# A change to a kernel

A Trainium2 kernel in raw Bass. Each change is traced through the code before it is run; then its result is given, and at the end why.

## The inputs

From the reference program:

~~~python
kernel_name = 'mk_xattn_ffn_d1_seqx_r8_a8bc39'
~~~

The reference program's inputs, by name, type and shape:

~~~text
x: float32 [8, 128, 256]
ctx_2048: float32 [8, 128, 256]
L0_xattn_Wh: float32 [2, 128, 128]
L0_xattn_wg_w: float32 [256, 256]
L0_xattn_wo_w: float32 [256, 256]
L0_xattn_gn_gamma: float32 [256]
L0_xattn_gn_beta: float32 [256]
L0_ffn_gate_w: float32 [64, 256]
L0_ffn_w_gate_up: float32 [64, 352, 256]
L0_ffn_w_down: float32 [64, 256, 176]
L0_ffn_ws_gate_up: float32 [704, 256]
L0_ffn_ws_down: float32 [256, 352]
~~~

## The kernel

This version passes the check below. Parts that the changes do not touch are left out, as marked.

~~~python
import numpy as np
import concourse.bass as bass
from concourse import mybir
from contextlib import ExitStack
B, S, D = 8, 128, 256
N = B * S
H, HD = 2, 128
KD = D // 128
E, F, TOPK = 64, 176, 6
SF = 2 * F
FC = 88
LN_EPS, GN_EPS, TOP_EPS = 1e-5, 1e-3, 1e-20
MAXE = N // 128
BLK = MAXE + 1
# ... lines 15 to 34 stand in the diff
        def sb(name, shape, dt=f32):
            return ctx.enter_context(nc.sbuf_tensor(name, shape, dt))
        def sem(name):
            return ctx.enter_context(nc.semaphore(name))
        X = sb("X", [128, B, D])
        CT = sb("CT", [128, H, N])
        XN = sb("XN", [128, B, D])
# ... lines 42 to 55 stand in the diff
        WSG = sb("WSG", [128, KD, 2 * SF])
        WSD = sb("WSD", [FC, SF // FC, D])
        GAM = sb("GAM", [128, KD])
        BET = sb("BET", [128, KD])
        CST = sb("CST", [128, 512])
        IDN, TRI, MASK = CST[:, 0:128], CST[:, 128:256], CST[:, 256:512]
# ... lines 62 to 76 stand in the diff
        RS1 = sb("RS1", [128, B])
        STG = sb("STG", [128, B, 6])
# ... lines 79 to 87 left out
        ZG = sb("ZG", [128, 2, KD, 128])
        ZT = sb("ZT", [128, 2, KD, 128])
# ... lines 90 to 92 left out
        TOP = sb("TOP", [128, 8])
        IDX = sb("IDX", [128, 8], u32)
        IDF = sb("IDF", [128, 2, 8])
        TS = sb("TS", [128, 1])
# ... lines 97 to 102 stand in the diff
        MS = sb("MS", [128, B + 1, E])
        WARM = sb("WARM", [128, 1])
        SEX = sb("SEX", [128, SF])
        SSG = sb("SSG", [128, SF])
        SAC = sb("SAC", [128, SF])
        SACT = sb("SACT", [FC, SF // FC, 128])
        OVF = sb("OVF", [128, COLS])
        PRE = sb("PRE", [128, COLS])
# ... lines 111 to 131 stand in the diff
        s_const, s_init = sem("s_const"), sem("s_init")
        s_wt, s_wtc, s_ww, s_wwc, s_p, s_pc, s_v, s_vc, s_xn, s_xt, s_xta, s_xtd = (
            sem(n) for n in ("s_wt", "s_wtc", "s_ww", "s_wwc", "s_p", "s_pc", "s_v", "s_vc", "s_xn", "s_xt", "s_xta", "s_xtd"))
        s_sc, s_a, s_wr, s_wrc, s_o = (sem(n) for n in ("s_sc", "s_a", "s_wr", "s_wrc", "s_o"))
        s_zt, s_zg, s_z, s_wo, s_x2, s_h, s_ht, s_htc = (
            sem(n) for n in ("s_zt", "s_zg", "s_z", "s_wo", "s_x2", "s_h", "s_ht", "s_htc"))
        s_lg, s_nm, s_ex, s_m, s_rk, s_slot = (sem(n) for n in ("s_lg", "s_nm", "s_ex", "s_m", "s_rk", "s_slot"))
        s_sgu, s_sex, s_sact, s_st, s_stc, s_sd, s_shc = (
            sem(n) for n in ("s_sgu", "s_sex", "s_sact", "s_st", "s_stc", "s_sd", "s_shc"))
# ... lines 141 to 160 stand in the diff
        def _(sp):
            def x_in(half):
                sp.dma_start(X[:, 4 * half:4 * half + 4, :], x[:, 4 * half:4 * half + 4, :]).then_inc(ld[f"x{half}"], 16)
# ... lines 164 to 170 stand in the diff
            x_in(1)
            ctx_in(1)
            sp.dma_start(CST[:, 128:512], cst[:, 128:512]).then_inc(ld["cst"], 16)
            sp.dma_start(WGT[:], wg).then_inc(ld["wg"], 16)
            sp.dma_start(WOT[:], wo).then_inc(ld["wo"], 16)
            sp.dma_start(GAM[:], gam).then_inc(ld["gb"], 16)
            sp.dma_start(BET[:], bet).then_inc(ld["gb"], 16)
# ... lines 178 to 198 stand in the diff
                sp.wait_ge(s_w[u % GRP], i * (32 * U // GRP) + 32 * (u // GRP))
# ... lines 200 to 226 stand in the diff
            sp.wait_ge(s_lrow, 16)
            with sp.Fori(1, E // U) as i:
                for u in range(U):
                    load_next(i, u, i * U + u)
            with sp.Fori(E // U, TILES // U + 1) as i:
                for g in range(0, U, GRP):
                    with sp.If(i * U + (g - 3) < T):
                        for u in range(g, g + GRP):
                            with sp.If(i * U + (u - 3) < T):
                                e = sp.value_load(LROW[0:1, bass.ds(i * (2 * U) + (2 * u + 1), 1)], min_val=0, max_val=E - 1)
                                load_next(i, u, e)
# ... lines 238 to 251 stand in the diff
            nc.gpsimd.iota(PM64[:], [[0, 1]], base=-E, channel_multiplier=1,
                           allow_small_or_imprecise_dtypes=True).then_inc(s_init, 1)
            pool.wait_ge(s_init, 3)
            nc.gpsimd.tensor_scalar(PMIN[:], PM64[:], float(E), float(E), ALU.add, ALU.min).then_inc(s_const, 1)
# ... lines 256 to 265 left out
            for i in range(B + 2):
# ... lines 267 to 269 left out
                for j in range(TOPK):
                    if j == 2 and i == 2:
                        group_scale(3)
                    if j == 2 and i < B:
# ... lines 274 to 315 stand in the diff
                        with pool.If(i * U + g < T):
                            for u in range(g, g + GRP):
                                with pool.If(i * U + u < T):
                                    step(i, u)
# ... lines 320 to 326 stand in the diff
            pool.dma_start(out[0:N, :], acc1[0:N, :], accum_op=ALU.add, max_dma_last_dim=8192).then_inc(s_fin, 16)
            pool.wait_ge(s_fin, 16)
        @block.scalar
        def _(act):
            def product(j):
                act.wait_ge(s_p, j + 1)
                nc.scalar.copy(PT[:, j % 2, (j // 2) * HALF:(j // 2 + 1) * HALF], PS[:, P_BANK[j], :]).then_inc(s_pc, 1)
# ... lines 334 to 345 left out
            def affine(b):
                act.wait_ge(s_zt, b + 1)
                ge(act, s_z, b - 1)
                for k in range(KD):
                    last = nc.scalar.activation(ZG[:, b % 2, k, :], PS[:, ZB, k * 128:(k + 1) * 128], ACT.Identity,
# ... lines 351 to 359 stand in the diff
            value(1)
            for j in range(2, 4):
                product(j)
            for g in range(2):
                act.wait_ge(s_xt, g + 1)
                nc.scalar.copy(XNT[:, :, g * 256:(g + 1) * 256],
                               PS[:, X_BANK[g], :].rearrange("p (k n) -> p k n", k=KD)).then_inc(s_xta, 1)
# ... lines 367 to 374 left out
            for i in range(STEPS):
# ... lines 376 to 385 left out
                if 0 <= i - 5 < B:
                    s = i - 5
                    act.wait_ge(s_sd, s + 1)
                    nc.scalar.copy(SH[:, s, :], PS[:, SDB, 0:D]).then_inc(s_shc, 1)
                if 0 <= i - 1 < B:
                    r = i - 1
                    act.wait_ge(s_nm, r + 1)
# ... lines 393 to 398 stand in the diff
                    s = i - 3
                    act.wait_ge(s_sgu, s + 1)
                    ge(act, s_sact, s)
                    nc.scalar.activation(SEX[:], PS[:, GATE, 0:SF], ACT.Tanh, scale=0.5).then_inc(s_sex, 1)
# ... lines 403 to 408 left out
                if i == 0:
                    normalise(2)
# ... lines 411 to 457 stand in the diff
            count = [0]
            def tick(ins):
                count[0] += 1
                ins.then_inc(s_dve, 1)
                return count[0]
            def need(n):
                dve.wait_ge(s_dve, n)
            def link(ins):
                need(tick(ins))
            v = nc.vector
            def x_stats(half):
                c = slice(4 * half, 4 * half + 4)
                dve.wait_ge(ld[f"x{half}"], 16)
                for b in range(4 * half, 4 * half + 4):
                    n = tick(v.bn_stats(ST1[:, b, :], X[:, b, :]))
                need(n)
                for b in range(4 * half, 4 * half + 4):
# ... lines 475 to 480 stand in the diff
                dve.wait_ge(s_r1, half + 1)
                for b in range(4 * half, 4 * half + 4):
                    v.tensor_scalar(XN[:, b, :], X[:, b, :], MV1[:, b, 0:1], RS1[:, b:b + 1],
                                    ALU.subtract, ALU.mult).then_inc(s_xn, 1)
            for g in range(2, 4):
                dve.wait_ge(s_xt, g + 1)
                v.tensor_copy(XNT[:, :, g * 256:(g + 1) * 256],
# ... lines 488 to 498 stand in the diff
                for b in (2 * g, 2 * g + 1):
                    n = tick(v.bn_stats(STG[:, b, :], heads_of(b)))
# ... lines 501 to 509 left out
            def h_rows(b):
# ... lines 511 to 513 left out
            def list_tiles():
                dve.wait_ge(s_cnt, 1)
                link(v.tensor_tensor(OVF[:].rearrange("p (k e) -> p k e", e=E),
                                     PS[:, LOGIT, 0:E].unsqueeze(1).to_broadcast([128, MAXE - 1, E]),
                                     THR[:].rearrange("p (k e) -> p k e", e=E), ALU.is_gt))
                link(v.tensor_tensor_scan(PRE[:], OVF[:], ZERO[:, 0:COLS], 0.0, ALU.add, ALU.add))
                link(v.tensor_scalar(LE[:], PRE[:], PM64[:, 0:1], 0.0, ALU.is_le, ALU.add, accum_out=CNT[:, 0:1]))
                link(v.tensor_tensor(CNT[:], CNT[:], PMIN[:], ALU.add))
# ... lines 522 to 527 stand in the diff
            for i in range(STEPS):
# ... lines 529 to 574 left out
                if r is not None:
# ... lines 576 to 579 left out
                    rt = tick(v.reciprocal(RT[:], TD[:]))
                    need(oh)
# ... lines 582 to 588 stand in the diff
                    group_bias(1)
                if b is not None and s is None:
                    h_rows(b)
                if s is not None:
                    dve.wait_ge(s_sex, s + 1)
                    ssg = tick(v.scalar_tensor_tensor(SSG[:], SEX[:], 1.0, PS[:, GATE, 0:SF], ALU.add, ALU.mult))
                    if b is not None:
                        h_rows(b)
                    need(ssg)
# ... lines 598 to 664 stand in the diff
            mm, tr = nc.tensor.matmul, nc.tensor.transpose
            def x_rows(g):
# ... lines 667 to 669 left out
                for k in range(KD):
                    for b in range(2):
                        last = tr(PS[:, X_BANK[g], (k * 2 + b) * 128:(k * 2 + b + 1) * 128],
# ... lines 673 to 752 left out
            for i in range(STEPS):
# ... lines 754 to 805 left out
                if 0 <= i - 3 < B:
# ... lines 807 to 811 left out
                    for g in range(2):
                        for k in range(KD):
                            last = mm(PS[:, GATE + g, 0:SF], HT[:, k, s * S:(s + 1) * S], WSG[:, k, g * SF:(g + 1) * SF],
                                      start=(k == 0), stop=(k == KD - 1))
                    last.then_inc(s_sgu, 1)
                if 0 <= i - 4 < B:
                    s = i - 4
                    if s == 0:
                        pe.wait_ge(ld["wsd"], 16)
                        pe.wait_ge(s_yn, B)
                    pe.wait_ge(s_stc, s + 1)
                    ge(pe, s_shc, s)
# ... lines 824 to 888 stand in the diff
    gam = (1.0 - 2.0 ** (-5.0 - np.arange(H, dtype=f))).astype(f)
    idx = np.arange(S, dtype=f)
# ... lines 891 to 895 left out
    return np.ascontiguousarray(np.concatenate([np.eye(128, dtype=f), tri, mask_t], axis=1), dtype=f)
def kernel(**inputs):
# ... lines 898 to 901 left out
    arrays = {
# ... lines 903 to 905 left out
        "wg": chunk(a["L0_xattn_wg_w"], 128),
        "wo": chunk(a["L0_xattn_wo_w"], 128),
# ... lines 908 to 915 stand in the diff
    }
    arrays = {k: np.ascontiguousarray(v) for k, v in arrays.items()}
# ... lines 918 to 924 left out
~~~

## The check

Each version is built for the chip and then run in the instruction-level simulator with its race detector on. The run must end, and the outputs must be finite and agree with the reference within bounds. A version can fail by a data race, a semaphore race, a deadlock, NaN or inf, wrong values, a read of memory that it has not written, or a refusal by the build. The simulator fills memory that was never written with NaN and refuses most reads of bytes that still belong to an earlier tile.

## Change 1, to the kernel above

~~~diff
--- before.py
+++ after.py
@@ -15,20 +15,25 @@
 COLS = (MAXE - 1) * E
 EXTRA = (N * TOPK) // 128
 TILES = E + EXTRA
+ROW = 272
+F1, F2 = 128, F - 128
+WROW = KD * 2 * F + D
 R = 16
 U = R
 GRP = 8
-LOOK_ID, LOOK_G, LOOK_R = 6, 5, 3
-XR = 4
+XR = 8
+YR = 8
+LOOK_X, LOOK_G, LOOK_R = XR - 1, 5, 3
+ZROWS = 8
 STEPS = B + 5
 P_BANK, V_BANK, SCORE = (2, 3, 6, 7), (4, 5, 0, 2), (3, 6)
 X_BANK, W_BANK = (0, 1, 0, 1), (0, 3, 0, 3)
 HALF = 4 * S
-def program(nc, x, ctxT, Wh, wg, wo, gam, bet, gw, wgu, wdn, wsg, wsd, cst, out):
+def program(nc, x, ctxT, Wh, wg, wo, gam, bet, gw, wa, wb, wsg, wsd, cst, out):
     f32, i32, u32 = mybir.dt.float32, mybir.dt.int32, mybir.dt.uint32
     ALU, ACT, AX = mybir.AluOpType, mybir.ActivationFunctionType, mybir.AxisListType
-    tbl = nc.dram_tensor("slot_table", [BLK * 128, E, 2], i32).ap()
-    hbuf = nc.dram_tensor("h_rows", [N + 128, D], f32).ap()
+    xs = nc.dram_tensor("x_slots", [E * N, ROW], f32).ap()
+    xm = xs[0:128 * E, :].rearrange("(r e) c -> r e c", e=E)
     acc1 = nc.dram_tensor("acc_odd", [N + 128, D], f32).ap()
     lst_d = nc.dram_tensor("tile_list", [128, 2], i32).ap()
     with ExitStack() as ctx:
@@ -42,14 +47,16 @@
         XNT = sb("XNT", [128, KD, N])
         PT = sb("PT", [128, H, N])
         HN = sb("HN", [128, B, D])
-        V = sb("V", [128, H, B, HD])
+        VXG = sb("VXG", [128, XR * ROW])
+        V = VXG[:, 0:H * B * HD].rearrange("p (h b e) -> p h b e", h=H, b=B)
+        XG = VXG[:, :].rearrange("p (g c) -> p g c", g=XR)
+        XP = sb("XP", [128, 2, TOPK, ROW])
         HT = CT
         WR = XN[:, :, :].rearrange("p b d -> p (b d)").rearrange("p (k n) -> p k n", k=KD)
         SH = XNT[:, :, :].rearrange("p k n -> p (k n)").rearrange("p (b d) -> p b d", b=B)
         YN = PT[:, :, :].rearrange("p h n -> p (h n)").rearrange("p (b d) -> p b d", b=B)
-        WH = sb("WH", [128, H, HD])
-        WHT = sb("WHT", [128, H, HD])
-        WW = sb("WW", [128, H, HD])
+        WH3 = sb("WH3", [128, 3 * H * HD])
+        WH, WHT, WW = (WH3[:, j * H * HD:(j + 1) * H * HD].rearrange("p (h e) -> p h e", h=H) for j in range(3))
         WGT = sb("WGT", [128, KD, D])
         WOT = sb("WOT", [128, KD, D])
         GWT = sb("GWT", [128, KD, E])
@@ -62,15 +69,17 @@
         ONE = sb("ONE", [128, 128])
         IOE = sb("IOE", [128, E])
         THR = sb("THR", [128, COLS])
+        RANKS = sb("RANKS", [128, BLK * E])
+        SPARE = sb("SPARE", [128, 3])
         PM64 = sb("PM64", [128, 1])
         PMIN = sb("PMIN", [128, 1])
         ZERO = sb("ZERO", [128, 512])
-        INIT = sb("INIT", [128, E, 2], i32)
-        PAY = sb("PAY", [128, B, TOPK, 2], i32)
+        PID = sb("PID", [128, TOPK], i32)
         SLOT = sb("SLOT", [128, B, TOPK], i32)
-        AT = sb("AT", [128, H, S])
-        AT0 = sb("AT0", [128, H, S])
-        AT1 = sb("AT1", [128, H, S])
+        ATB = sb("ATB", [128, 3 * H * S])
+        AT, AT0, AT1 = (ATB[:, j * H * S:(j + 1) * H * S].rearrange("p (h s) -> p h s", h=H) for j in range(3))
+        VAL = ATB[:, 0:BLK * E]
+        DMP = WH3[:, 0:BLK * E]
         NHALF = sb("NHALF", [128, 1])
         ST1 = sb("ST1", [128, B, 6])
         MV1 = sb("MV1", [128, B, 2])
@@ -97,6 +106,7 @@
         TD = sb("TD", [128, 1])
         RT = sb("RT", [128, 1])
         OH = sb("OH", [128, 2, TOPK, E])
+        XI = OH[:, :, :, :].rearrange("p n j e -> p (n j e)")[:, 0:BLK * E]
         SEL = sb("SEL", [128, TOPK, E])
         RK = sb("RK", [128, TOPK])
         M = sb("M", [128, 2, E])
@@ -111,21 +121,18 @@
         LE = sb("LE", [128, COLS])
         CNT = sb("CNT", [128, 1])
         LST = sb("LST", [128, 2], i32)
+        XIR = sb("XIR", [128, U], i32)
         TT = sb("TT", [1, 1], i32)
         LROW = sb("LROW", [1, 256], i32)
-        TBL = V[:, :, :, :].rearrange("p h b e -> p (h b e)")[:, 0:BLK * E * 2].bitcast(i32)
-        IDR = sb("IDR", [128, U, 2], i32)
-        XG, YS = YN[:, 0:XR, :], YN[:, XR:XR + 4, :]
-        f32r = mybir.dt.float32r
-        XTH = sb("XTH", [128, 2, KD, 128], f32r)
-        XTL = sb("XTL", [128, 2, KD, 128], f32r)
-        WGH = sb("WGH", [128, 2, 2 * SF], f32r)
-        WGL = sb("WGL", [128, 2, 2 * SF], f32r)
+        IDR = sb("IDR", [128, U], i32)
+        YS = YN
+        XT = sb("XT", [128, 2, KD, 128])
         SG = sb("SG", [128, 2, F])
         AC = sb("AC", [128, 2, F])
-        ATT = sb("ATT", [FC, 2, 2, 128])
-        WGU = sb("WGU", [128, R * 2 * SF])
-        WDN = sb("WDN", [FC, R * 2 * D])
+        ATT = sb("ATT", [128, 2, 2, 128])
+        WA = sb("WA", [128, R * WROW])
+        WB = sb("WB", [F2, R * D])
+        ZROW = WA[:, (R - 3) * WROW:(R - 3) * WROW + ZROWS * ROW]
         RANK, ZB, WO, STB, LOGIT, GATE, UP, SDB = range(8)
         PS = ctx.enter_context(nc.psum_tensor("PS", [128, 8, 512], f32))
         ld = {n: sem("ld_" + n) for n in ("ctx0", "ctx1", "wh", "x0", "x1", "idn", "cst", "wg", "wo", "gb", "gw", "wsg", "wsd")}
@@ -141,20 +148,26 @@
         s_v1, s_r1, s_vg, s_rg, s_nb, s_yn, s_v2, s_r2 = (
             sem(n) for n in ("s_v1", "s_r1", "s_vg", "s_rg", "s_nb", "s_yn", "s_v2", "s_r2"))
         s_cnt, s_list, s_lstd, s_lrow = sem("s_cnt"), sem("s_list"), sem("s_lstd"), sem("s_lrow")
-        s_tsc, s_tbl, s_tbl_more, s_hst, s_ost = sem("s_tsc"), sem("s_tbl"), sem("s_tbl_more"), sem("s_hst"), sem("s_ost")
+        s_tsc, s_xp, s_ost = [sem("s_tsc0"), sem("s_tsc1")], sem("s_xp"), sem("s_ost")
+        s_xi, s_xinit = sem("s_xi"), sem("s_xinit")
         s_dve = sem("s_dve")
         s_w = [sem(f"s_w{u}") for u in range(GRP)]
         s_g = [sem(f"s_g{u}") for u in range(XR)]
+        s_og = [sem(f"s_og{u}") for u in range(XR)]
         s_acc = [sem(f"s_acc{u}") for u in range(2)]
-        s_id, s_xg, s_xgc, s_gu, s_sg, s_act, s_at, s_atc, s_d, s_y = (
-            sem(n) for n in ("m_id", "m_xt", "m_xtc", "m_gu", "m_sg", "m_act", "m_at", "m_atc", "m_d", "m_y"))
-        s_xl, s_wh, s_wl = sem("m_xl"), sem("m_wh"), sem("m_wl")
-        s_fin, s_turn, s_sp = sem("s_fin"), sem("s_turn"), sem("s_sp")
+        s_id, s_xr, s_xt2, s_gu, s_sg, s_act, s_at, s_atc, s_d, s_y = (
+            sem(n) for n in ("m_id", "m_xr", "m_xt", "m_gu", "m_sg", "m_act", "m_at", "m_atc", "m_d", "m_y"))
+        s_fin, s_turn, s_xturn, s_sp = sem("s_fin"), sem("s_turn"), sem("s_xturn"), sem("s_sp")
         s_more = [sem(n) for n in ("more_sp", "more_pool", "more_act", "more_dve", "more_pe")]
         block = ctx.enter_context(nc.Block())
         def ge(eng, s, v):
             if not isinstance(v, int) or v > 0:
                 eng.wait_ge(s, v)
+        def rows_loaded(eng, i, w, late):
+            if late or (isinstance(i, int) and i * U + w >= E):
+                eng.wait_ge(s_og[w % XR], i * (16 * U // XR) + (16 * (w // XR + 1) - 16 * E // XR))
+            else:
+                eng.wait_ge(s_g[w % XR], i * (16 * U // XR) + 16 * (w // XR + 1))
         def heads_of(b):
             return PS[:, 4 + b // 2, (b % 2) * D:(b % 2 + 1) * D]
         @block.sync
@@ -164,7 +177,7 @@
             def ctx_in(half):
                 cols = slice(half * HALF, (half + 1) * HALF)
                 sp.dma_start(CT[:, :, cols], ctxT[:, :, cols]).then_inc(ld[f"ctx{half}"], 16)
-            sp.dma_start(WH[:], Wh).then_inc(ld["wh"], 16)
+            sp.dma_start(WH, Wh).then_inc(ld["wh"], 16)
             sp.dma_start(IDN, cst[:, 0:128]).then_inc(ld["idn"], 16)
             ctx_in(0)
             x_in(0)
@@ -178,21 +191,20 @@
             sp.dma_start(GWT[:], gw).then_inc(ld["gw"], 16)
             sp.dma_start(WSG[:], wsg).then_inc(ld["wsg"], 16)
             sp.dma_start(WSD[:], wsd).then_inc(ld["wsd"], 16)
+            sp.wait_ge(s_xinit, 1)
+            sp.dma_start(xs[0:128 * E, :].rearrange("(p k r) c -> p k (r c)", p=128, r=ZROWS),
+                         ZROW.unsqueeze(1).to_broadcast([128, E // ZROWS, ZROWS * ROW])).then_inc(s_xinit, 16)
             sp.wait_ge(s_const, 1)
-            blocks = "(k p) e c -> p k (e c)"
-            sp.dma_start(tbl.rearrange(blocks, p=128),
-                         INIT[:].rearrange("p e c -> p (e c)").unsqueeze(1).to_broadcast([128, BLK, 2 * E])).then_inc(s_init, 16)
             sp.dma_start(acc1[N:N + 128, :], ZERO[:, 0:D]).then_inc(s_init, 16)
-            sp.dma_start(hbuf[N:N + 128, :], ZERO[:, 0:D]).then_inc(s_init, 16)
             sp.dma_start(out[N:N + 128, :], ZERO[:, 0:D]).then_inc(s_init, 16)
             def shared_out(s):
                 sp.wait_ge(s_shc, s + 1)
                 sp.dma_start(acc1[s * S:(s + 1) * S, :], SH[:, s, :]).then_inc(s_ost, 16)
             def load(u, e):
-                gu, dn = ((wgu[e], wdn[e]) if isinstance(e, int) else
-                          (wgu[bass.ds(e, 1)].rearrange("o p n -> (o p) n"), wdn[bass.ds(e, 1)].rearrange("o p n -> (o p) n")))
-                sp.dma_start(WGU[:, u * 2 * SF:(u + 1) * 2 * SF], gu).then_inc(s_w[u % GRP], 16)
-                sp.dma_start(WDN[:, u * 2 * D:(u + 1) * 2 * D], dn).then_inc(s_w[u % GRP], 16)
+                big, rest = ((wa[e], wb[e]) if isinstance(e, int) else
+                             (wa[bass.ds(e, 1)].rearrange("o p n -> (o p) n"), wb[bass.ds(e, 1)].rearrange("o p n -> (o p) n")))
+                sp.dma_start(WA[:, u * WROW:(u + 1) * WROW], big).then_inc(s_w[u % GRP], 16)
+                sp.dma_start(WB[:, u * D:(u + 1) * D], rest).then_inc(s_w[u % GRP], 16)
             def load_next(i, u, e):
                 sp.wait_ge(s_d, i * U + (u - R + 1))
                 sp.sem_inc(s_sp)
@@ -200,27 +212,21 @@
                 sp.sem_inc(s_sp)
                 load(u, e)
             for t in range(R):
+                if t == R - 3:
+                    sp.wait_ge(s_xinit, 17)
                 ge(sp, s_w[t % GRP], 32 * (t // GRP))
                 load(t, t)
             for i in range(B + 2):
                 if i < B:
                     sp.wait_ge(s_x2, i + 1)
                     sp.dma_start(out[i * S:(i + 1) * S, :], X[:, i, :]).then_inc(s_ost, 16)
-                    sp.wait_ge(s_h, i + 1)
-                    sp.dma_start(hbuf[i * S:(i + 1) * S, :], HN[:, i, :]).then_inc(s_hst, 16)
                 if i >= 5:
                     shared_out(i - 5)
             sp.wait_ge(s_list, 1)
             sp.dma_start(lst_d, LST[:]).then_inc(s_lstd, 16)
             shared_out(B - 3)
-            sp.wait_ge(s_tsc, 16 * TOPK * B)
-            sp.dma_start(TBL[:, 0:2 * E], tbl[0:128].rearrange("p e c -> p (e c)")).then_inc(s_tbl, 16)
-            sp.wait_ge(s_g[0], 16)
             for s in range(B - 2, B):
                 shared_out(s)
-            sp.wait_ge(s_g[XR - 1], 16)
-            sp.dma_start(TBL[:, 2 * E:].rearrange("p (k n) -> p k n", k=BLK - 1),
-                         tbl[128:].rearrange("(k p) e c -> p k (e c)", p=128)).then_inc(s_tbl_more, 16)
             sp.wait_ge(s_lstd, 16)
             sp.dma_start(LROW[:], lst_d.rearrange("(o t) c -> o (t c)", o=1)).then_inc(s_lrow, 16)
             T = sp.value_load(TT[0:1, 0:1], min_val=E, max_val=TILES - 1)
@@ -238,14 +244,20 @@
                         sp.sem_inc(s_more[0])
         @block.gpsimd
         def _(pool):
-            nc.gpsimd.memset(INIT[:], 0).then_inc(s_init, 1)
-            pool.wait_ge(s_init, 1)
-            nc.gpsimd.memset(ZERO[:], 0.0).then_inc(s_init, 1)
-            nc.gpsimd.iota(INIT[:, :, 0], [[0, E]], base=N, channel_multiplier=1)
+            nc.gpsimd.memset(ZERO[:], 0.0).then_inc(s_init, 2)
             nc.gpsimd.memset(ONE[:], 1.0)
             nc.gpsimd.memset(MS[:, 0, :], 0.0)
             nc.gpsimd.memset(NHALF[:], -0.5)
-            nc.gpsimd.iota(PAY[:, :, :, 0], [[S, B], [0, TOPK]], base=0, channel_multiplier=1)
+            nc.gpsimd.memset(XP[:, :, :, D + 2:ROW], 0.0)
+            nc.gpsimd.iota(PID[:], [[0, TOPK]], base=0, channel_multiplier=1)
+            nc.gpsimd.iota(RANKS[:], [[128, BLK], [0, E]], base=0, channel_multiplier=1,
+                           allow_small_or_imprecise_dtypes=True)
+            nc.gpsimd.iota(SPARE[:, 0:1], [[0, 1]], base=N, channel_multiplier=1,
+                           allow_small_or_imprecise_dtypes=True)
+            nc.gpsimd.iota(SPARE[:, 1:2], [[0, 1]], base=-N, channel_multiplier=-1,
+                           allow_small_or_imprecise_dtypes=True)
+            nc.gpsimd.iota(SPARE[:, 2:3], [[0, 1]], base=0, channel_multiplier=E,
+                           allow_small_or_imprecise_dtypes=True)
             nc.gpsimd.iota(IOE[:], [[1, E]], base=0, channel_multiplier=0, allow_small_or_imprecise_dtypes=True)
             nc.gpsimd.iota(THR[:], [[128, MAXE - 1], [0, E]], base=128, channel_multiplier=0,
                            allow_small_or_imprecise_dtypes=True)
@@ -274,42 +286,47 @@
                         pool.wait_ge(s_v2, i + 1)
                         ge(pool, s_h, i)
                         nc.gpsimd.tensor_tensor(RS2[:], VE2[:], NHALF[:], ALU.pow).then_inc(s_r2, 1)
-                    if k == 0 and j == 0:
-                        pool.wait_ge(s_init, 3 + 4 * 16)
                     if 0 <= k:
                         if j == 0:
+                            if k == 0:
+                                pool.wait_ge(s_xinit, 17)
+                            pool.wait_ge(s_xp, k + 1)
                             pool.wait_ge(s_slot, k + 1)
-                        pool.indirect_dma_start(tbl.rearrange("r e c -> (r e) c"),
-                                                bass.IndirectOffsetOnAxis(ap=SLOT[:, k, j:j + 1], axis=0),
-                                                PAY[:, k, j, :], None).then_inc(s_tsc, 16)
-            def gather(g, idr):
-                pool.indirect_dma_start(XG[:, g, :], None, hbuf,
-                                        bass.IndirectOffsetOnAxis(ap=IDR[:, idr, 0:1], axis=0)).then_inc(s_g[g], 16)
+                        pool.indirect_dma_start(xs, bass.IndirectOffsetOnAxis(ap=SLOT[:, k, j:j + 1], axis=0),
+                                                XP[:, k % 2, j, :], None).then_inc(s_tsc[k % 2], 16)
+            def gather(i, w):
+                t = i * U
+                pool.wait_ge(s_xi, t + (w - E + 1))
+                ge(pool, s_act, t + (w - XR + 1))
+                pool.sem_inc(s_turn)
+                pool.indirect_dma_start(XG[:, w % XR, :].bitcast(i32), None, xs.bitcast(i32),
+                                        bass.IndirectOffsetOnAxis(ap=XIR[:, w % U:w % U + 1], axis=0)).then_inc(s_og[w % XR], 16)
             def step(i, u):
                 t = i * U
-                ge(pool, s_id, t + (u + LOOK_G + 1))
-                ge(pool, s_xg, t + (u + LOOK_G - XR + 1))
+                if isinstance(i, int) and i == 0 and u == 0:
+                    pool.wait_ge(s_init, 3 + 2 * 16)
+                    pool.wait_ge(s_ost, 32 * B)
+                if (isinstance(i, int) and t + u + LOOK_G >= E) or (not isinstance(i, int) and late):
+                    gather(i, u + LOOK_G)
+                pool.wait_ge(s_id, t + (u + 1))
                 pool.sem_inc(s_turn)
-                gather((u + LOOK_G) % XR, (u + LOOK_G) % U)
-                if isinstance(i, int) and u == 0:
-                    pool.wait_ge(s_ost, 32 * B)
-                ge(pool, s_y, t + (u + 1))
+                pool.wait_ge(s_y, t + (u + 1))
                 ge(pool, s_acc[u % 2], i * (16 * U // 2) + 16 * (u // 2))
                 pool.sem_inc(s_turn)
                 pool.indirect_dma_start((out, acc1)[u % 2],
-                                        bass.IndirectOffsetOnAxis(ap=IDR[:, u, 0:1], axis=0),
-                                        YS[:, u % 4, :], None, compute_op=ALU.add).then_inc(s_acc[u % 2], 16)
-            pool.wait_ge(s_hst, 16 * B)
-            for t in range(LOOK_G):
-                ge(pool, s_id, t + 1)
-                ge(pool, s_xg, t - XR + 1)
-                gather(t % XR, t)
-            T = pool.value_load(TT[0:1, 0:1], min_val=E, max_val=TILES - 1)
+                                        bass.IndirectOffsetOnAxis(ap=IDR[:, u:u + 1], axis=0),
+                                        YS[:, u % YR, :], None, compute_op=ALU.add).then_inc(s_acc[u % 2], 16)
+            late = False
             for u in range(U):
                 step(0, u)
-            with pool.Fori(1, E // U) as i:
+            with pool.Fori(1, E // U - 1) as i:
                 for u in range(U):
                     step(i, u)
+            for u in range(U):
+                step(E // U - 1, u)
+            late = True
+            pool.wait_ge(s_list, 1)
+            T = pool.value_load(TT[0:1, 0:1], min_val=E, max_val=TILES - 1)
             with pool.Fori(E // U, TILES // U) as i:
                 with pool.If(i * U < T):
                     for g in range(0, U, GRP):
@@ -320,7 +337,7 @@
                             pool.sem_inc(s_more[1])
                     pool.sem_inc(s_more[1])
             for g in range(XR):
-                pool.wait_ge(s_g[g], (T + (LOOK_G + XR - 1 - g)) // XR * 16)
+                pool.wait_ge(s_og[g], ((T + (LOOK_G + XR - 1 - g)) // XR - E // XR) * 16)
             pool.wait_ge(s_acc[0], (T + 1) // 2 * 16)
             pool.wait_ge(s_acc[1], T // 2 * 16)
             pool.sem_inc(s_turn)
@@ -351,9 +368,9 @@
                                                 bias=BET[:, k:k + 1], scale=GAM[:, k:k + 1])
                 last.then_inc(s_zg, 1)
             act.wait_ge(s_wt, 1)
-            nc.scalar.copy(WHT[:], PS[:, 0, 0:256].rearrange("p (h e) -> p h e", h=H)).then_inc(s_wtc, 1)
+            nc.scalar.copy(WHT, PS[:, 0, 0:256].rearrange("p (h e) -> p h e", h=H)).then_inc(s_wtc, 1)
             act.wait_ge(s_ww, 1)
-            nc.scalar.copy(WW[:], PS[:, 1, 0:256].rearrange("p (h e) -> p h e", h=H)).then_inc(s_wwc, 1)
+            nc.scalar.copy(WW, PS[:, 1, 0:256].rearrange("p (h e) -> p h e", h=H)).then_inc(s_wwc, 1)
             for j in range(2):
                 product(j)
             value(0)
@@ -393,6 +410,9 @@
                     ge(act, s_m, r)
                     nc.scalar.activation(EX[:], PS[:, LOGIT, 0:E], ACT.Exp, bias=NM[:, 0:1],
                                          accum_out=ZS[:, 0:1]).then_inc(s_ex, 1)
+                    ge(act, s_tsc[r % 2], 16 * TOPK * (r // 2))
+                    nc.scalar.copy(XP[:, r % 2, :, 0:D],
+                                   HN[:, r, :].unsqueeze(1).to_broadcast([128, TOPK, D])).then_inc(s_xp, 1)
                 if i + 1 < B:
                     affine(i + 1)
                 if 0 <= i - 3 < B:
@@ -411,47 +431,60 @@
                 if i in (2, 3):
                     normalise(2 * i)
                     normalise(2 * i + 1)
-            def rows_in(t, v):
-                ge(act, s_xg, t + (v + 1))
-                ge(act, s_gu, t + (v - 1))
-                nc.scalar.copy(XTH[:, v % 2, :, :],
-                               PS[:, v % 2, 0:256].rearrange("p (k n) -> p k n", k=KD)).then_inc(s_xgc, 1)
-            def weights_high(i, w):
-                act.wait_ge(s_w[w % GRP], i * (32 * U // GRP) + 32 * (w // GRP + 1))
-                ge(act, s_gu, i * U + (w - 1))
-                nc.scalar.copy(WGH[:, w % 2, :], WGU[:, w % R * 2 * SF:(w % R + 1) * 2 * SF]).then_inc(s_wh, 1)
-            def silu(t, v):
-                ge(act, s_gu, t + (v + 1))
-                ge(act, s_act, t + (v - 1))
-                nc.scalar.activation(SG[:, v % 2, :], PS[:, 2 + v % 2, 0:F], ACT.Silu).then_inc(s_sg, 1)
+            def x_load(w, e):
+                rows = xm[:, e, :] if isinstance(e, int) else xm[:, bass.ds(e, 1), :].rearrange("r o c -> r (o c)")
+                act.dma_start(XG[:, w % XR, :], rows).then_inc(s_g[w % XR], 16)
+            def rows_in(t, w):
+                ge(act, s_xr, t + (w + 1))
+                ge(act, s_gu, t + (w - 1))
+                nc.scalar.copy(XT[:, w % 2, :, :],
+                               PS[:, w % 2, 0:256].rearrange("p (k n) -> p k n", k=KD)).then_inc(s_xt2, 1)
+            def silu(t, w):
+                act.wait_ge(s_gu, t + (w + 1))
+                ge(act, s_act, t + (w - 1))
+                nc.scalar.activation(SG[:, w % 2, :], PS[:, 2 + w % 2, 0:F], ACT.Silu).then_inc(s_sg, 1)
             def step(i, u):
                 t = i * U
                 silu(t, u + 1)
-                weights_high(i, u + 3)
-                ge(act, s_d, t + (u + 1))
-                ge(act, s_acc[u % 2], i * (16 * U // 2) + 16 * (u // 2 - 1))
-                nc.scalar.copy(YS[:, u % 4, :], PS[:, 6 + u % 2, 0:D]).then_inc(s_y, 1)
+                w = u + LOOK_X
+                if not isinstance(i, int) or t + w < E:
+                    ge(act, s_act, t + (w - XR + 1))
+                    act.sem_inc(s_xturn)
+                    x_load(w, t + w)
+                finish_step(i, u)
+            def late_step(i, u):
+                silu(i * U, u + 1)
+                finish_step(i, u)
+            def finish_step(i, u):
+                t = i * U
                 rows_in(t, u + LOOK_R)
-            weights_high(0, 0)
-            weights_high(0, 1)
+                act.wait_ge(s_d, t + (u + 1))
+                n = u - YR
+                ge(act, s_acc[n % 2], i * (16 * U // 2) + 16 * (n // 2 + 1))
+                nc.scalar.copy(YS[:, u % YR, :], PS[:, 6 + u % 2, 0:D]).then_inc(s_y, 1)
+            for p in range(2):
+                act.wait_ge(s_tsc[p], 16 * TOPK * B // 2)
+            for w in range(LOOK_X):
+                x_load(w, w)
             rows_in(0, 0)
+            rows_in(0, 1)
             silu(0, 0)
-            weights_high(0, 2)
-            rows_in(0, 1)
             rows_in(0, 2)
+            for u in range(U):
+                step(0, u)
+            with act.Fori(1, E // U - 1) as i:
+                for u in range(U):
+                    step(i, u)
+            for u in range(U):
+                step(E // U - 1, u)
             act.wait_ge(s_list, 1)
             T = act.value_load(TT[0:1, 0:1], min_val=E, max_val=TILES - 1)
-            for u in range(U):
-                step(0, u)
-            with act.Fori(1, E // U) as i:
-                for u in range(U):
-                    step(i, u)
             with act.Fori(E // U, TILES // U) as i:
                 for g in range(0, U, GRP):
                     with act.If(i * U + g < T):
                         for u in range(g, g + GRP):
                             with act.If(i * U + u < T):
-                                step(i, u)
+                                late_step(i, u)
                         act.sem_inc(s_more[2])
         @block.vector
         def _(dve):
@@ -475,6 +508,7 @@
                     n = tick(v.bn_aggr(MV1[:, b, :], ST1[:, b, :]))
                 need(n)
                 v.tensor_scalar(VE1[:, c], MV1[:, c, 1], LN_EPS, None, ALU.add).then_inc(s_v1, 1)
+            v.memset(ZROW, 0.0).then_inc(s_xinit, 1)
             x_stats(0)
             x_stats(1)
             for half in range(2):
@@ -488,11 +522,11 @@
                               PS[:, X_BANK[g], :].rearrange("p (k n) -> p k n", k=KD)).then_inc(s_xtd, 1)
             dve.wait_ge(ld["cst"], 16)
             dve.wait_ge(s_sc, 1)
-            link(v.scalar_tensor_tensor(AT0[:], PS[:, SCORE[0]:SCORE[1] + 1:SCORE[1] - SCORE[0], 0:S],
+            link(v.scalar_tensor_tensor(AT0, PS[:, SCORE[0]:SCORE[1] + 1:SCORE[1] - SCORE[0], 0:S],
                                         float(np.float32(1.0) / np.sqrt(np.float32(HD))),
                                         MASK.rearrange("p (h s) -> p h s", h=H), ALU.mult, ALU.mult))
-            link(v.scalar_tensor_tensor(AT1[:], AT0[:], -1.0, AT0[:], ALU.mult, ALU.max))
-            v.tensor_scalar(AT[:], AT1[:], 1.0, None, ALU.max).then_inc(s_a, 1)
+            link(v.scalar_tensor_tensor(AT1, AT0, -1.0, AT0, ALU.mult, ALU.max))
+            v.tensor_scalar(AT, AT1, 1.0, None, ALU.max).then_inc(s_a, 1)
             def group_stats(g):
                 c = slice(2 * g, 2 * g + 2)
                 dve.wait_ge(s_o, g + 1)
@@ -522,6 +556,22 @@
                 link(v.tensor_copy(LST[:, 0:1], CNT[:]))
                 v.tensor_scalar(TT[:], PRE[0:1, COLS - 1:COLS], float(E), None, ALU.add)
                 v.tensor_scalar(LST[:, 1:2], LST[:, 0:1], E - 1, None, ALU.bitwise_and).then_inc(s_list, 1)
+            def mark_rows():
+                dve.wait_ge(s_cnt, 1)
+                link(v.tensor_tensor(VAL.rearrange("p (k e) -> p k e", e=E),
+                                     PS[:, LOGIT, 0:E].unsqueeze(1).to_broadcast([128, BLK, E]),
+                                     RANKS[:].rearrange("p (k e) -> p k e", e=E), ALU.is_gt))
+                v.tensor_scalar(DMP, VAL, SPARE[:, 1:2], SPARE[:, 0:1], ALU.mult, ALU.add)
+            def overflow_rows(part):
+                if part == 0:
+                    n = tick(v.scalar_tensor_tensor(XI.rearrange("p (k e) -> p k e", e=E),
+                                                    RANKS[:].rearrange("p (k e) -> p k e", e=E), float(E),
+                                                    IOE[:].unsqueeze(1).to_broadcast([128, BLK, E]), ALU.mult, ALU.add))
+                elif part == 1:
+                    n = tick(v.scalar_tensor_tensor(XI, XI, SPARE[:, 2:3], VAL, ALU.subtract, ALU.mult))
+                else:
+                    n = tick(v.tensor_scalar(XI, XI, SPARE[:, 2:3], None, ALU.add))
+                return n
             group_stats(0)
             group_bias(0)
             dve.wait_ge(s_const, 1)
@@ -582,7 +632,9 @@
                     ge(dve, s_rk, r - 1)
                     m = tick(v.tensor_reduce(M[:, r % 2, :], OH[:, r % 2, :, :].rearrange("p j e -> p e j"), AX.X, ALU.add))
                     need(rt)
-                    v.tensor_scalar(PAY[:, r, :, 1].bitcast(f32), TOP[:, 0:TOPK], RT[:, 0:1], None, ALU.mult)
+                    ge(dve, s_tsc[r % 2], 16 * TOPK * (r // 2))
+                    v.tensor_scalar(XP[:, r % 2, :, D + 1], TOP[:, 0:TOPK], RT[:, 0:1], None, ALU.mult)
+                    v.tensor_scalar(XP[:, r % 2, :, D].bitcast(i32), PID[:], r * S, None, ALU.add)
                     need(m)
                     v.tensor_tensor(MS[:, r + 1, :], MS[:, r, :], M[:, r % 2, :], ALU.add).then_inc(s_m, 1)
                 if i == 0:
@@ -598,67 +650,63 @@
                     ge(dve, s_st, s)
                     v.scalar_tensor_tensor(SAC[:], SSG[:], 0.5, PS[:, UP, 0:SF], ALU.mult, ALU.mult).then_inc(s_sact, 1)
                 if k == B - 1:
+                    mark_rows()
                     list_tiles()
-            def entries(t, w, col):
-                v.tensor_copy(IDR[:, w % U, :], TBL[:, bass.ds(col * 2, 2)] if not isinstance(col, int)
-                              else TBL[:, 2 * col:2 * col + 2]).then_inc(s_id, 1)
+            def rows_to(w, col):
+                c = slice(col, col + 1) if isinstance(col, int) else bass.ds(col, 1)
+                v.scalar_tensor_tensor(IDR[:, w % U:w % U + 1], XG[:, w % XR, D:D + 1].bitcast(i32), VAL[:, c], DMP[:, c],
+                                       ALU.mult, ALU.add).then_inc(s_id, 1)
             def hidden(t, w):
-                ge(dve, s_sg, t + (w + 1))
+                dve.wait_ge(s_sg, t + (w + 1))
                 ge(dve, s_at, t + (w - 1))
-                v.scalar_tensor_tensor(AC[:, w % 2, :], SG[:, w % 2, :], IDR[:, w % U, 1:2].bitcast(f32),
+                v.scalar_tensor_tensor(AC[:, w % 2, :], SG[:, w % 2, :], XG[:, w % XR, D + 1:D + 2],
                                        PS[:, 2 + w % 2, F:2 * F], ALU.mult, ALU.mult).then_inc(s_act, 1)
-            def rows_low(t, w):
-                ge(dve, s_xgc, t + (w + 1))
-                v.tensor_tensor(XTL[:, w % 2, :, :], PS[:, w % 2, 0:256].rearrange("p (k n) -> p k n", k=KD),
-                                XTH[:, w % 2, :, :], ALU.subtract).then_inc(s_xl, 1)
-            def weights_low(t, w, k):
-                ge(dve, s_wh, t + (w + 1))
-                ge(dve, s_gu, t + (w - 1))
-                cols = slice(k * SF, (k + 1) * SF)
-                v.tensor_tensor(WGL[:, w % 2, cols], WGU[:, (w % R * 2 + k) * SF:(w % R * 2 + k + 1) * SF],
-                                WGH[:, w % 2, cols], ALU.subtract).then_inc(s_wl, 1)
-            def step(i, u, listed):
+            def overflow_index(i, w):
+                col = dve.value_load(LROW[0:1, bass.ds(i * (2 * U) + 2 * w, 1)], min_val=0, max_val=BLK * E - 1)
+                v.tensor_copy(XIR[:, w % U:w % U + 1], XI[:, bass.ds(col, 1)]).then_inc(s_xi, 1)
+            def step(i, u):
                 t = i * U
-                ge(dve, s_at, t + (u + 1))
+                dve.wait_ge(s_at, t + (u + 1))
                 ge(dve, s_d, t + (u - 1))
                 v.tensor_copy(ATT[:, u % 2, :, :],
-                              PS[0:FC, 4 + u % 2, 0:256].rearrange("p (c n) -> p c n", c=2)).then_inc(s_atc, 1)
-                rows_low(t, u + 2)
-                weights_low(t, u + 2, 0)
-                hidden(t, u + 1)
-                weights_low(t, u + 2, 1)
-                w = u + LOOK_ID
-                ge(dve, s_acc[(w - U) % 2], i * (16 * U // 2) + 16 * ((w - U) // 2 + 1))
-                if listed:
+                              PS[:, 4 + u % 2, 0:256].rearrange("p (c n) -> p c n", c=2)).then_inc(s_atc, 1)
+                w = u + 1
+                if late:
                     col = dve.value_load(LROW[0:1, bass.ds(i * (2 * U) + 2 * w, 1)], min_val=0, max_val=BLK * E - 1)
                 else:
                     col = t + w
-                entries(t, w, col)
-            dve.wait_ge(s_tbl, 16)
-            for w in range(LOOK_ID):
-                entries(0, w, w)
-            dve.wait_ge(s_id, LOOK_ID)
-            for w in range(2):
-                for k in range(KD):
-                    weights_low(0, w, k)
-            rows_low(0, 0)
+                rows_loaded(dve, i, w, late and not isinstance(i, int))
+                ge(dve, s_acc[w % 2], i * (16 * U // 2) + 16 * ((w - U) // 2 + 1))
+                rows_to(w, col)
+                hidden(t, w)
+                if late:
+                    overflow_index(i, u + LOOK_X)
+            late = False
+            dve.wait_ge(s_g[0], 16)
+            rows_to(0, 0)
             hidden(0, 0)
-            rows_low(0, 1)
+            for u in range(U):
+                step(0, u)
+                if u in (4, 6, 8):
+                    need(overflow_rows((u - 4) // 2))
+            with dve.Fori(1, E // U - 1) as i:
+                for u in range(U):
+                    step(i, u)
+            dve.wait_ge(s_lrow, 16)
+            for w in range(LOOK_X):
+                overflow_index(0, E + w)
+            for u in range(U - 1):
+                step(E // U - 1, u)
             dve.wait_ge(s_list, 1)
             T = dve.value_load(TT[0:1, 0:1], min_val=E, max_val=TILES - 1)
-            for u in range(U):
-                step(0, u, False)
-            with dve.Fori(1, E // U - 1) as i:
-                for u in range(U):
-                    step(i, u, False)
-            dve.wait_ge(s_lrow, 16)
-            dve.wait_ge(s_tbl_more, 16)
-            with dve.Fori(E // U - 1, TILES // U) as i:
+            late = True
+            step(E // U - 1, U - 1)
+            with dve.Fori(E // U, TILES // U) as i:
                 for g in range(0, U, GRP):
                     with dve.If(i * U + g < T):
                         for u in range(g, g + GRP):
                             with dve.If(i * U + u < T):
-                                step(i, u, True)
+                                step(i, u)
                         dve.sem_inc(s_more[3])
         @block.tensor
         def _(pe):
@@ -824,65 +872,61 @@
                     for c in range(SF // FC):
                         last = mm(PS[:, SDB, 0:D], SACT[:, c, :], WSD[:, c, :], start=(c == 0), stop=(c == SF // FC - 1))
                     last.then_inc(s_sd, 1)
-            def rows(w):
-                g = w % XR
+            def rows(i, w, late=False):
+                t = i * U
+                rows_loaded(pe, i, w, late)
+                ge(pe, s_xt2, t + (w - 1))
                 for k in range(KD):
-                    last = tr(PS[:, w % 2, k * 128:(k + 1) * 128], XG[:, g, k * 128:(k + 1) * 128], IDN)
-                last.then_inc(s_xg, 1)
-            def gate_up(t, w):
-                for n, (rows_part, weights_part) in enumerate(((XTL, WGH), (XTH, WGH), (XTH, WGL))):
-                    for k in range(KD):
-                        if n == 2:
-                            ge(pe, s_wl, KD * t + (KD * w + k + 1))
-                        last = mm(PS[:, 2 + w % 2, 0:SF], rows_part[:, w % 2, k, :], weights_part[:, w % 2, k * SF:(k + 1) * SF],
-                                  start=(n == 0 and k == 0), stop=(n == 2 and k == KD - 1))
-                last.then_inc(s_gu, 1)
-            def step(i, u):
+                    last = tr(PS[:, w % 2, k * 128:(k + 1) * 128], XG[:, w % XR, k * 128:(k + 1) * 128], IDN)
+                last.then_inc(s_xr, 1)
+            def gate_up(t, w, k):
+                return mm(PS[:, 2 + w % 2, 0:SF], XT[:, w % 2, k, :],
+                          WA[:, w % R * WROW + k * SF:w % R * WROW + (k + 1) * SF], start=(k == 0), stop=(k == KD - 1))
+            def gate_up_waits(i, w):
                 t = i * U
+                pe.wait_ge(s_w[w % GRP], i * (32 * U // GRP) + 32 * (w // GRP + 1))
+                pe.wait_ge(s_xt2, t + (w + 1))
+                ge(pe, s_act, t + (w - 1))
+            def step(i, u, late=False):
+                t = i * U
+                w = u + 1
+                gate_up_waits(i, w)
+                gate_up(t, w, 0)
                 pe.wait_ge(s_act, t + (u + 1))
                 ge(pe, s_atc, t + (u - 1))
-                for c in range(2):
-                    last = tr(PS[0:FC, 4 + u % 2, c * 128:(c + 1) * 128], AC[:, u % 2, c * FC:(c + 1) * FC], IDN)
-                last.then_inc(s_at, 1)
-                w = u + 1
-                pe.wait_ge(s_xl, t + (w + 1))
-                pe.wait_ge(s_wh, t + (w + 1))
-                pe.wait_ge(s_act, t + w)
-                gate_up(t, w)
+                tr(PS[:, 4 + u % 2, 0:128], AC[:, u % 2, 0:F1], IDN)
+                tr(PS[0:F2, 4 + u % 2, 128:256], AC[:, u % 2, F1:F], IDN).then_inc(s_at, 1)
+                gate_up(t, w, 1).then_inc(s_gu, 1)
+                rows(i, u + LOOK_R, late)
                 pe.wait_ge(s_atc, t + (u + 1))
                 ge(pe, s_y, t + (u - 1))
-                for c in range(2):
-                    last = mm(PS[:, 6 + u % 2, 0:D], ATT[:, u % 2, c, :], WDN[:, u * 2 * D + c * D:u * 2 * D + (c + 1) * D],
-                              start=(c == 0), stop=(c == 1))
-                last.then_inc(s_d, 1)
-                w = u + LOOK_R
-                pe.wait_ge(s_g[w % XR], i * (16 * U // XR) + 16 * (w // XR + 1))
-                pe.wait_ge(s_xl, t + (w - 1))
-                rows(w)
+                mm(PS[:, 6 + u % 2, 0:D], ATT[:, u % 2, 0, :], WA[:, u * WROW + KD * SF:(u + 1) * WROW], start=True, stop=False)
+                mm(PS[:, 6 + u % 2, 0:D], ATT[0:F2, u % 2, 1, :], WB[:, u * D:(u + 1) * D],
+                   start=False, stop=True).then_inc(s_d, 1)
             pe.wait_ge(s_sact, B)
             for f in range(3):
                 mm(PS[:, 2, :], ZERO[:, 0:128], ZERO[:], start=True, stop=True)
-            pe.wait_ge(s_g[0], 16)
-            rows(0)
-            pe.wait_ge(s_xl, 1)
-            pe.wait_ge(s_wh, 1)
-            gate_up(0, 0)
-            for w in (1, 2):
-                pe.wait_ge(s_g[w], 16)
-                rows(w)
+            rows(0, 0)
+            rows(0, 1)
+            gate_up_waits(0, 0)
+            gate_up(0, 0, 0)
+            gate_up(0, 0, 1).then_inc(s_gu, 1)
+            rows(0, 2)
             pe.wait_ge(s_list, 1)
             T = pe.value_load(TT[0:1, 0:1], min_val=E, max_val=TILES - 1)
             for u in range(U):
                 step(0, u)
-            with pe.Fori(1, E // U) as i:
+            with pe.Fori(1, E // U - 1) as i:
                 for u in range(U):
                     step(i, u)
+            for u in range(U):
+                step(E // U - 1, u)
             with pe.Fori(E // U, TILES // U) as i:
                 for g in range(0, U, GRP):
                     with pe.If(i * U + g < T):
                         for u in range(g, g + GRP):
                             with pe.If(i * U + u < T):
-                                step(i, u)
+                                step(i, u, True)
                         pe.sem_inc(s_more[4])
 def shape_constants():
     f = np.float32
@@ -908,8 +952,10 @@
         "gam": a["L0_xattn_gn_gamma"].reshape(KD, 128).T,
         "bet": a["L0_xattn_gn_beta"].reshape(KD, 128).T,
         "gw": chunk(a["L0_ffn_gate_w"].T, 128),
-        "wgu": a["L0_ffn_w_gate_up"].reshape(E, SF, KD, 128).transpose(0, 3, 2, 1).reshape(E, 128, KD * SF),
-        "wdn": a["L0_ffn_w_down"].reshape(E, D, 2, FC).transpose(0, 3, 2, 1).reshape(E, FC, 2 * D),
+        "wa": np.concatenate([
+            a["L0_ffn_w_gate_up"].reshape(E, SF, KD, 128).transpose(0, 3, 2, 1).reshape(E, 128, KD * SF),
+            a["L0_ffn_w_down"].transpose(0, 2, 1)[:, 0:F1, :]], axis=2),
+        "wb": a["L0_ffn_w_down"].transpose(0, 2, 1)[:, F1:F, :],
         "wsg": chunk(a["L0_ffn_ws_gate_up"].T, 128),
         "wsd": chunk(a["L0_ffn_ws_down"].T, FC),
         "cst": shape_constants(),
~~~

### Trace

1. Hunks in order.
- Constants: ROW=272, F1/F2=128/48, WROW=960, XR=YR=8, LOOK_X=7, ZROWS=8.
- DRAM: `tbl` and `hbuf` go; `xs` [65536,272] and its view `xm` arrive.
- SBUF: V and XG share VXG; XP is new; DMP aliases WH3, VAL aliases ATB, XI aliases OH, YS=YN, ZROW lies in WA.
- Semaphores: `s_tsc` becomes two; s_xp, s_xi, s_xinit, s_og[8], s_xr, s_xt2, s_xturn are new; `rows_loaded` is new.
- SP: zero-fills xs, loads wa/wb, loses the table loads.
- Pool: new iotas, scatter of XP rows into xs, gather only for overflow tiles.
- ACT: fills XP, issues `x_load`, new step order.
- DVE: ZROW memset, mark_rows, overflow_rows, rows_to, overflow_index.
- PE: two-matmul gate_up, transposes split 128/48.
- Host: wa, wb.

2. SBUF space, per partition. Growth: VXG +512 B, XP 13056, RANKS 2304, WA 61440 against WGU 45056 (+16384), XT 2048. Removed: WDN 32768 against WB 16384 (−16384), XTH/XTL 4096, WGH/WGL 11264, INIT 512, PAY 384. The net is about +1.7 KiB. Some allocations are left out, so no total can be formed.

3. ZROW. It spans WA columns 13·960=12480 to 14656, inside slots 13, 14 and 15. DVE memset raises s_xinit to 1, SP waits for 1, and the DMA brings it to 17. `if t == R - 3: sp.wait_ge(s_xinit, 17)` holds loads 13 to 15. Pool waits for 17 before the first scatter. Coverage is 128·8·8 = 8192 rows = 128·E.

4. s_init. The memset adds 2 and PM64 adds 1, giving 3. SP's two DMAs come after `s_const`, giving 35 = `3 + 2 * 16`, which pool waits for before the first accumulate.

5. XP reuse. ACT and DVE both wait on `s_tsc[r % 2] >= 96·(r // 2)` before writing. For r=2 that is 96, all six scatters of block 0. Block 2's scatters need s_xp≥3, which follows that wait, so no later increment can fill the count. Columns are disjoint: 0:256 from ACT, 256 and 257 from DVE, 258:272 from the pool memset. Is DVE's part complete before the scatter? The s_slot increment lies in lines left out. The same holds for ACT's read of HN[r], ordered through s_nm.

6. XG over V. The first `x_load` follows `s_tsc[p] >= 384` for both parities, so after all routing; the V readers lie in omitted lines earlier in that chain. For slot reuse, x_load(w) waits for s_act≥w−7, meaning hidden(w−8) is done. hidden follows s_sg, s_gu, s_xt2 and s_xr, so PE's transposes of that slot are done. rows_to(w−8) is a read issued just before hidden on the in-order DVE queue. s_g counts: w=8 needs 32 on s_g[0]; i=3, w=15 needs 96+32=128 on s_g[7], the 8th load.

7. Late tiles. `rows_loaded` for w=16 (tile 64) at i=3 gives 96+48−128=16 on s_og[0]. For i=4, w=3 (tile 67) it gives 128+16−128=16. Pool gathers tiles 64 to 68 at i=3, u=11..15, and up to T+4 later. The final wait with T=64: g=0 gives 76//8−8=1, g=5 gives 71//8−8=0, matching tiles 64 to 68. DVE supplies s_xi up to tile T+6. XIR slot reuse: tile 80 is written at DVE step 73, after rows_loaded(74), long after gather 64 was awaited.

8. Deadlock check. DVE step(u) needs s_at u+1, x tile u+1 and s_sg u+2. PE step(u) needs s_xt2 u+2, s_act u+1, x tile u+3 and s_atc u+1. ACT step(u): silu(u+1) needs s_gu u+2 (PE step u); x_load needs s_act≥u; rows_in(u+3) needs s_xr u+4 (PE step u, before the s_atc wait); s_d u+1 follows. In the prologue rows(0,2) needs s_xt2≥1, and rows_in(0,2) needs s_gu≥1; both are supplied. Gather(64) at pool step 59 needs s_act≥57 and s_xi≥1, both produced earlier. No cycle appears.

9. PSUM banks.
- Banks 0/1: rows(w) waits for s_xt2≥w−1, the copy of w−2.
- Banks 2/3: gate_up(w) waits for s_act≥w−1; silu and hidden are chained by s_sg. The transposes between its two matmuls go to banks 4/5 and leave the group alone.
- Bank LOGIT=4: mark_rows reads it before list_tiles, and PE waits on s_list before step 0.
- Banks 6/7: the down matmul waits for s_y≥u−1.

10. Widened ATT copy. It now reads `PS[:, 4 + u % 2, 0:256]` on 128 partitions, while the second transpose writes only partitions 0:48 of columns 128:256. Were partitions 48..127 ever written? `heads_of(b)` places b=0 in bank 4, columns 0:256, and b=2 in bank 5, columns 0:256, and `bn_stats` reads them on all partitions. They hold finite earlier data of the same tensor PS. The matmul reads only `ATT[0:F2, ..., 1, :]`.

11. VAL and DMP. mark_rows links VAL before DMP reads it. DMP has no tick, but list_tiles follows with several `link` waits on the same in-order queue before rows_to(0,0). AT and WH readers belong to the attention phase, ahead of s_cnt. For values, a valid row gives id·1 + (−(N+p) + N+p) = id, and an invalid one gives N+p. The stale id is zero from the fill or a small integer, so the product is finite. `RANKS` = 128k+p matches the columns of VAL.

12. XI over OH. OH holds 768 elements and XI 576. Each part is closed by `need(...)`, at u=4, 6, 8, after routing. Part 0 gives rank·64+e. Parts 1 and 2 send invalid entries to row 64p, which lies in the zero-filled region. Valid entries point at scattered rows; the largest, from rank 1023, is 65535. This agrees with `xm` row r·E+e, provided the unchanged SLOT keeps the old `(r e)` layout, which `tbl.rearrange("r e c -> (r e) c")` shows.

13. IDR and YS. rows_to(w) waits on s_acc[w%2] for tile w−16: i=1, w=1 needs 128+16·(−8+1)=16, tile 1's accumulate. The ACT copy waits for tile u−8: i=0, u=8 needs 16 on s_acc[0]. Pool waits on s_id t+u+1 and s_y. The first YS write overwrites YN; it follows s_d, behind `pe.wait_ge(s_sact, B)`.

14. Weights. gate_up_waits waits on s_w for both DMAs of the tile. The tail tiles w=T..T+1: SP loads while index −3 < T, so they exist. load_next waits on s_d for tile −16, whose down matmul is the slot's last reader. The wa layout puts 704 gate/up columns before 256 down columns, matching `KD * SF`.

15. Operands. rows_to mixes an int32 stream with fp32 operands, converted on read. `VAL[:, c]` as a pointer scalar at a register-held column is new, and the Trainium skill does not say whether that is refused. ACT issues plain HWDGE DMAs, and no pool operand touches PSUM.

16. Weighing. No printed line gives a certain fault. The remaining risks are unlinked same-engine DVE pairs (XP writes before s_slot, DMP before rows_to) and the register-offset scalar. The riskiest new access is the reload of XG while DVE and PE read it, closed by `ge(act, s_act, t + (w - XR + 1))`. The forecast is a pass, with a data race as the next most likely outcome.

Verdict before the run: it passes the check (chance of passing: 62 in 100).

### Result

The version failed with a semaphore race.

~~~text
SemaphoreRace: The program ends on core 0 but no engine of the core is ordered after these semaphore increments. Wait for each on core 0 before the program ends (a plain Pool drain also waits for Pool's own DMAs):
  semaphore $172 s_w0: SP (I-830) (incremented it to 304), SP (I-835) (incremented it to 320)
  semaphore $179 s_w7: SP (I-782) (incremented it to 272), SP (I-787) (incremented it to 288)
~~~

## Trying a fix

The message names the last two weight tiles. Each tile adds 32 to its semaphore, in two DMAs of 16, so 304 and 320 on `s_w0` are tile 72, and 272 and 288 on `s_w7` are tile 71. SP loads while `i * U + (u - 3) < T`, through tile T+2, which makes T 70. PE's `gate_up_waits(i, w)` with `w = u + 1` stops at tile T. The removed `weights_high(i, u + 3)` on ACT had waited through T+2; dropping that call set the fault off. Step 14 checked only that awaited tiles are loaded. A repair can make loads and waits end at one tile. Shortening SP's guards by two does so without fetching unused weights; the `g` guard gets the same bound.

~~~diff
--- before.py
+++ after.py
@@ -237,7 +237,7 @@
             with sp.Fori(E // U, TILES // U + 1) as i:
                 for g in range(0, U, GRP):
-                    with sp.If(i * U + (g - 3) < T):
+                    with sp.If(i * U + (g - 1) < T):
                         for u in range(g, g + GRP):
-                            with sp.If(i * U + (u - 3) < T):
+                            with sp.If(i * U + (u - 1) < T):
                                 e = sp.value_load(LROW[0:1, bass.ds(i * (2 * U) + (2 * u + 1), 1)], min_val=0, max_val=E - 1)
                                 load_next(i, u, e)
~~~

With T at 70 the last load is tile 70, which takes `s_w6` to 288; PE's wait for w=70 is 4·64+32=288. With T at 64, tile 64 still loads, since 63 < 64, so PE cannot starve. The other DMA semaphores have closing waits in print, and no space changes. The main risk is a wrong value or another fault that this end-of-program report hid. Chance of passing: 85 in 100.

The patched version ran through, but was refused by a rule of the check.

~~~text
negative_wait: it waits on a semaphore against a negative constant, or a register that may be negative, for which a chip waits for ever: leave such a wait out: ['Pool_tmp_2314', 'Pool_tmp_2323', 'Pool_tmp_2332', 'Pool_tmp_2341', 'Pool_tmp_2350', 'Pool_tmp_2359', 'Pool_tmp_2368', 'Pool_tmp_2377']
loaded_wait: it waits on a semaphore against a value that is loaded from memory and that nothing bounds; a chip waits for ever on a negative one: load it with value_load(min_val=, max_val=), which asserts them, or wait against max(value, 0): ['Pool_tmp_2314', 'Pool_tmp_2323', 'Pool_tmp_2332', 'Pool_tmp_2341', 'Pool_tmp_2350', 'Pool_tmp_2359', 'Pool_tmp_2368', 'Pool_tmp_2377']
~~~

### A second try, on top of the first

The run shows the first fault gone: `SemaphoreRace` is no longer reported and the version ran through. A rule of the check now refuses eight Pool waits, which the first report hid. They match the eight closing waits on `s_og[g]`, one per `range(XR)`, against `((T + (LOOK_G + XR - 1 - g)) // XR - E // XR) * 16`. With T at least 64 its value is at least 0, yet the check reports the registers as unbounded and possibly negative. The deleted form, `(T + ...) // XR * 16`, had no subtraction; the added `- E // XR` likely loses the bound. A repair must supply a count that needs none. DVE can store the extra-tile total beside T, for Pool to load with bounds 0 and `EXTRA - 1`. The waits' values stay unchanged because XR divides E.

~~~diff
--- before.py
+++ after.py
@@ -123,5 +123,5 @@
         LST = sb("LST", [128, 2], i32)
         XIR = sb("XIR", [128, U], i32)
-        TT = sb("TT", [1, 1], i32)
+        TT = sb("TT", [1, 2], i32)
         LROW = sb("LROW", [1, 256], i32)
         IDR = sb("IDR", [128, U], i32)
@@ -337,6 +337,7 @@
                             pool.sem_inc(s_more[1])
                     pool.sem_inc(s_more[1])
+            extra = pool.value_load(TT[0:1, 1:2], min_val=0, max_val=EXTRA - 1)
             for g in range(XR):
-                pool.wait_ge(s_og[g], ((T + (LOOK_G + XR - 1 - g)) // XR - E // XR) * 16)
+                pool.wait_ge(s_og[g], (extra + (LOOK_G + XR - 1 - g)) // XR * 16)
             pool.wait_ge(s_acc[0], (T + 1) // 2 * 16)
             pool.wait_ge(s_acc[1], T // 2 * 16)
@@ -555,5 +556,6 @@
                 link(v.tensor_tensor(CNT[:], CNT[:], PMIN[:], ALU.add))
                 link(v.tensor_copy(LST[:, 0:1], CNT[:]))
-                v.tensor_scalar(TT[:], PRE[0:1, COLS - 1:COLS], float(E), None, ALU.add)
+                v.tensor_scalar(TT[0:1, 0:1], PRE[0:1, COLS - 1:COLS], float(E), None, ALU.add)
+                v.tensor_scalar(TT[0:1, 1:2], PRE[0:1, COLS - 1:COLS], 0.0, None, ALU.add)
                 v.tensor_scalar(LST[:, 1:2], LST[:, 0:1], E - 1, None, ALU.bitwise_and).then_inc(s_list, 1)
             def mark_rows():
~~~

With T at 70, `extra` is 6, and g=0 gives (6+12)//8·16=32, the same as before. Nothing is subtracted, so the value is never negative, and the load states its bounds. Both `TT` writes precede the `s_list` increment on DVE, and Pool loads after that wait. `TT` grows by four bytes. The risk is that the rule refuses the added load or a left-out line reads `TT` whole; neither looks likely. Chance of passing: 88 in 100.

The patched version passed the check.

The run confirms both patches together; it was not run on a chip. The guards cure the race and give up only loads whose weights no instruction read; a late wait on `s_w` would also have served. The `TT` hunk leaves Pool's counts as they were and only makes their bound visible. The first try's "The other DMA semaphores have closing waits in print" is false: no printed line waits on `ld["gb"]`, so that part rests on left-out lines. Its "without fetching unused weights" is too wide: tile T is still loaded, and no instruction reads its `WB` slot. The second try's "A repair must supply a count that needs none" is too strict: the message also accepts a wait against `max(value, 0)`.

## Why change 1 failed

The deciding rule comes from the first message: some engine must be ordered after each such increment before the program ends. In the passing kernel, ACT's wait at `u + 3` reached as far as SP's guard. No instruction reads the two surplus loads, so the code gives them no path to the output.

The second refusal gives another rule: a wait against a value loaded from memory needs a bound that the check can see, and must not possibly be negative. T is at least E, so the difference of the two quotients was never below 0. The bounds stated on T did not satisfy the check once a quotient had E // XR taken from it; those stated on the stored T − E do.

The trace in hindsight. Step 14 went wrong: "The tail tiles w=T..T+1: SP loads while index −3 < T, so they exist." It asked only whether each awaited load is issued, not whether each issued load is awaited. Its range is also false: PE's `w = u + 1` ends at T. Running the last trip of both loops would have left two loads with no waiter.

No step listed the waits removed with `weights_high`, whose `u + 3` matched the 3 in SP's guard. Step 7 made this end-of-program count for `s_og`, and the same count for `s_w` was missing.

Step 7's closing counts hold, at 1 for g=0 and 0 for g=5. It did not ask whether the check could see that they are never negative, which is what the second refusal turned on and what the patched version supplies.

Step 16 weighed other risks than the ones the messages report. Its sentence "No printed line gives a certain fault" is false: SP's guard `(u - 3) < T` and PE's `w = u + 1` are both printed, and together they give the first fault.

To carry over. When a change removes or shortens a consumer's look-ahead in a prefetch pipeline, run the last trip of the producer's guard and of every remaining wait on its semaphore. Confirm that on each semaphore some wait reaches the full count that the issued DMAs add. Where a wait's count comes from a loaded value, confirm too that its bound can be seen not to be negative.
